# A change to a kernel

A Trainium2 kernel in raw Bass. Each change is traced through the code before it is run; then its result is given, and at the end why.

## The inputs

From the reference program:

~~~python
kernel_name = 'mk_adj_resnorm_d4_adj_r2_ae16e1'
~~~

The reference program's inputs, by name, type and shape:

~~~text
x: float32 [16, 512, 128]
adj: float32 [512, 512]
L0_gnn_alpha_train: float32 [512]
L0_gnn_w: float32 [128, 128]
L0_gnn_d: float32 [128]
L0_gnn_fc_in_w: float32 [128, 128]
L0_gnn_fc_in_b: float32 [128]
L1_gnn_W1: float32 [256, 128]
L1_gnn_b1: float32 [256]
L1_gnn_g1: float32 [256]
L1_gnn_be1: float32 [256]
L1_gnn_W2: float32 [128, 256]
L1_gnn_b2: float32 [128]
L1_gnn_g2: float32 [128]
L1_gnn_be2: float32 [128]
L2_gnn_W: float32 [128, 384]
L3_gnn_W: float32 [128, 128]
L3_gnn_a: float32 [256, 1]
~~~

## The kernel

This version passes the check below. Parts that the changes do not touch are left out, as marked.

~~~python
from contextlib import ExitStack
from math import comb
import concourse.bass as bass
from concourse import mybir
F32 = mybir.dt.float32
F32R = mybir.dt.float32r
BF16 = mybir.dt.bfloat16
ALU = mybir.AluOpType
ACT = mybir.ActivationFunctionType
AX = mybir.AxisListType
P = 128
B, N, D = 16, 512, 128
NT = N // P
STEPS = 8
DT = 1.0 / STEPS
BABY = 3
H, HD = 4, D // 4
# ... lines 18 to 20 left out
CREDIT = 2
def after(b, per, k=None):
    return (b + CREDIT) * per + (per if k is None else k)
def hold(eng, gate):
    eng.sem_inc(gate, 1)
def flat(ap):
    return ap.rearrange("p a b -> p (a b)")
# ... lines 28 to 33 left out
def setup_constants(nc, ctx, m, ins, bank):
    def sb(name, shape, dt=F32):
        return ctx.enter_context(nc.sbuf_tensor(name, shape, dt))
    m.X = sb("X", [P, B, NT, D])
    m.ident = sb("ident", [P, P])
# ... lines 39 to 43 left out
def layer0_setup(nc, ctx, m, ins, bank):
    def keep(name, shape, dt=F32):
        return ctx.enter_context(nc.sbuf_tensor(name, shape, dt))
# ... lines 47 to 51 left out
    with ExitStack() as own:
        def sb(name, shape, dt=F32):
            return own.enter_context(nc.sbuf_tensor(name, shape, dt))
# ... lines 55 to 77 left out
        Y = sb("Y", [P, 2, NT])
# ... lines 79 to 248 left out
        def _(pe):
            def transposes(src, done):
                for q in range(NT):
                    for t in range(NT):
                        last = pe.transpose(bank[q][:, t * P:t * P + P], src[:, t, q * P:q * P + P], m.ident[:])
# ... lines 254 to 267 left out
            for q in range(NT):
                for t in range(NT):
                    last = pe.matmul(bank[7][:, q:q + 1], A1[:, t, q * P:q * P + P], ones[:, 0:1],
# ... lines 271 to 280 left out
            for t in range(NT):
                for q in range(NT):
                    last = pe.matmul(bank[7][:, 8 + t:9 + t], LTf[:, q, t * P:t * P + P], Y[:, 0, q:q + 1],
# ... lines 284 to 291 left out
            for power, (mov, done, ready, freed) in enumerate(((m.LT, t_L2, v_LTl, v_Ahl), (m.L2T, t_L3, v_L2l, v_L2l))):
                pe.wait_ge(ready, NT)
                for q in range(NT):
                    pe.wait_ge(freed, q + 1)
                    for k in range(NT):
                        s = slice(q * P, q * P + P)
                        last = three_pass(pe, bank[q][:], (Lr[0][:, k, s], Lr[1][:, k, s]),
# ... lines 299 to 306 left out
def pairs(eng, steps, depth, step):
    def alive(s):
        return [0 <= s - k < steps for k in range(depth)]
    lead = (depth - 1) + (depth - 1) % 2
    for s in range(lead):
        step(s, s % 2, alive(s), s // 2)
    with eng.Fori(lead // 2, steps // 2) as r:
        for parity in range(2):
            step(r * 2 + parity, parity, [True] * depth, r)
    for s in range(steps, steps + depth - 1):
        step(s, s % 2, alive(s), s // 2)
def tile_of(X, b, t):
    return X[:, bass.ds(b, 1), t].rearrange("p a d -> p (a d)")
def batch_of(X, b):
    return X[:, bass.ds(b, 1)].rearrange("p a t d -> p (a t) d")
def batch_flat(X, b):
    return X[:, bass.ds(b, 1)].rearrange("p a t d -> p (a t d)")
class Norm:
    def __init__(self, nc, ctx, m, name):
# ... lines 326 to 329 left out
        self.gate = ctx.enter_context(nc.semaphore(f"{name}_gate"))
        self.s_stats, self.s_aggr, self.s_eps, self.s_rstd, self.s_x = (
            ctx.enter_context(nc.semaphore(f"{name}_{x}")) for x in ("stats", "aggr", "eps", "rstd", "x"))
# ... lines 333 to 339 left out
    def statistics(self, dve, i, parity, r):
        dve.wait_ge(self.s_eps, i - 1)
        for k in range(4):
            dve.bn_stats(self.stats[parity][:, k], r[:, k]).then_inc(self.s_stats, 1)
        dve.wait_ge(self.s_stats, i * 4 + 4)
        hold(dve, self.gate)
        for k in range(4):
            dve.bn_aggr(self.aggr[parity][:, k], self.stats[parity][:, k]).then_inc(self.s_aggr, 1)
    def root(self, pool, i, parity):
        rstd = self.rstd[parity]
        pool.wait_ge(self.s_aggr, i * 4 + 4)
        pool.wait_ge(self.s_x, (i - 1) * 4)
        hold(pool, self.gate)
        pool.tensor_scalar(rstd[:], self.aggr[parity][:, :, 1], EPS, 1.0, ALU.add, ALU.mult).then_inc(self.s_eps, 1)
        pool.wait_ge(self.s_eps, i + 1)
        pool.tensor_tensor(rstd[:], rstd[:], self.m.neg_half[:, 0:4], ALU.pow).then_inc(self.s_rstd, 1)
    def apply(self, dve, i, parity, r, out):
        dve.wait_ge(self.s_rstd, i + 1)
        for k in range(4):
            dve.tensor_scalar(out(k), r[:, k], self.aggr[parity][:, k, 0:1], self.rstd[parity][:, k:k + 1],
                              ALU.subtract, ALU.mult).then_inc(self.s_x, 1)
def layer0(nc, m, bank):
    GB = 4
    groups = B // GB
    with ExitStack() as own:
        def sb(name, shape, dt=F32):
            return own.enter_context(nc.sbuf_tensor(name, shape, dt))
        def sem(name):
            return own.enter_context(nc.semaphore(name))
# ... lines 369 to 374 left out
        norm = Norm(nc, own, m, "n0")
        gate = sem("gate")
# ... lines 377 to 491 left out
        def _(pe):
# ... lines 493 to 495 left out
            with pe.Fori(0, groups) as g:
                for bb in range(GB):
# ... lines 498 to 500 left out
                    for t in range(NT):
                        last = pe.transpose(psum_y[0][:, t * P:t * P + P], Xf[par][:, t], m.ident[:])
                    last.then_inc(y_ps, 1)
                    pe.wait_ge(x_lo, after(b, 1))
                    for i, mat in ((1, m.LT), (2, m.L2T)):
                        pe.wait_ge(y_lo, after(b - 1, BABY, i + 1))
                        for k in range(NT):
                            last = three_pass(pe, psum_y[i][:], [h[:, k] for h in Xr[par]], [h[:, k] for h in mat],
                                              start=(k == 0), stop=(k == NT - 1))
                        last.then_inc(y_ps, 1)
                    for t in range(NT):
                        pe.wait_ge(y_lo, after(b, BABY))
                        pe.wait_ge(g_sb, after(b, NT, t - 1))
                        for i in range(BABY):
                            last = three_pass(pe, psum_g[t % 2][:, 0:BABY * D],
# ... lines 516 to 518 left out
                for k in range(2 * NT):
# ... lines 520 to 522 left out
                    for q in range(NT):
                        last = three_pass(pe, psum_h[k % 2][:], [h[:, q, t * P:t * P + P] for h in m.L3T],
# ... lines 525 to 530 left out
def layer1(nc, m, ins, bank):
    with ExitStack() as own:
        def sb(name, shape, dt=F32):
            return own.enter_context(nc.sbuf_tensor(name, shape, dt))
# ... lines 535 to 549 left out
def layer1_first(nc, m, ins, bank, W1T, W2T, par1, par2, Hb, st1):
    with ExitStack() as own:
        def sb(name, shape, dt=F32):
            return own.enter_context(nc.sbuf_tensor(name, shape, dt))
        def sem(name):
            return own.enter_context(nc.semaphore(name))
# ... lines 556 to 577 left out
        def _(act):
# ... lines 579 to 582 left out
            def step(s, par, alive, nth):
                if alive[0]:
                    act.wait_ge(a_ps, after(s - 2, 1))
                    act.copy(flat(Xr[par][0][:]), batch_flat(m.X, s)).then_inc(x_hi, 1)
                    act.wait_ge(a_ps, after(s, 1))
                    act.wait_ge(h_ps, after(s - 2, CH))
                    act.copy(agT[par][0][:], bank[par][:]).then_inc(a_hi, 1)
                if alive[1]:
                    b = s - 1
                    for c in range(CH):
                        act.wait_ge(h_ps, after(b, CH, c + 1))
                        act.activation(Hb[:, c, bass.ds(b, 1)].rearrange("p a n -> p (a n)"),
                                       bank[2 + 2 * (1 - par) + c][:], ACT.Identity,
                                       bias=par1[:, 0, c:c + 1]).then_inc(h_sb, 1)
            pairs(act, B, 2, step)
        @block.vector
        def _(dve):
# ... lines 600 to 607 left out
            def step(s, par, alive, nth):
                if alive[0]:
                    dve.wait_ge(x_hi, after(s, 1))
                    dve.tensor_tensor(flat(Xr[par][1][:]), batch_flat(m.X, s), flat(Xr[par][0][:].bitcast(F32)),
                                      ALU.subtract).then_inc(x_lo, 1)
                    dve.wait_ge(a_hi, after(s, 1))
                    dve.tensor_tensor(agT[par][1][:], bank[par][:], agT[par][0][:].bitcast(F32),
                                      ALU.subtract).then_inc(a_lo, 1)
                if alive[1]:
                    b = s - 1
                    for c in range(CH):
                        dve.wait_ge(h_sb, after(b, CH, c + 1))
                        dve.bn_stats(st1[:, c, bass.ds(b, 1)].rearrange("p a n -> p (a n)"),
                                     Hb[:, c, bass.ds(b, 1)].rearrange("p a n -> p (a n)")).then_inc(h_st, 1)
            pairs(dve, B, 2, step)
        @block.tensor
        def _(pe):
# ... lines 625 to 627 left out
            for k, w in enumerate((w1, w2)):
                for c in range(CH):
                    pe.transpose(bank[7][:, (k * CH + c) * P:(k * CH + c + 1) * P], w[:, c], m.ident[:]).then_inc(w_ps, 1)
            def step(s, par, alive, nth):
                if alive[0]:
                    pe.wait_ge(x_lo, after(s, 1))
                    pe.wait_ge(a_lo, after(s - 2, 1))
                    for k in range(NT):
                        last = three_pass(pe, bank[par][:], [h[:, k] for h in Xr[par]], [h[:, k] for h in m.AhT],
                                          start=(k == 0), stop=(k == NT - 1))
                    last.then_inc(a_ps, 1)
                if alive[1]:
                    b = s - 1
                    pe.wait_ge(a_lo, after(b, 1))
                    pe.wait_ge(w_lo, 2)
                    for c in range(CH):
                        pe.wait_ge(h_sb, after(b - 2, CH, c + 1))
                        three_pass(pe, bank[2 + 2 * (1 - par) + c][:], [h[:, c] for h in W1T],
                                   [h[:] for h in agT[1 - par]]).then_inc(h_ps, 1)
            pairs(pe, B, 2, step)
def batch_norm_affine(nc, m, name, st, par, aff, channels):
    with ExitStack() as own:
# ... lines 650 to 653 left out
        root = own.enter_context(nc.semaphore(f"{name}_root"))
# ... lines 655 to 657 left out
        def _(dve):
            for c in range(channels):
                dve.bn_aggr(mv[:, c], st[:, c].rearrange("p b s -> p (b s)")).then_inc(agg, 1)
            dve.wait_ge(root, 2)
            dve.tensor_tensor(aff[:, 0], ve[:], par[:, 1], ALU.mult).then_inc(out, 1)
            dve.wait_ge(out, 1)
            dve.tensor_tensor(ms[:], mv[:, :, 0], aff[:, 0], ALU.mult).then_inc(out, 1)
            dve.wait_ge(out, 2)
            dve.tensor_tensor(aff[:, 1], par[:, 2], ms[:], ALU.subtract).then_inc(out, 1)
        @block.gpsimd
        def _(pool):
            pool.wait_ge(agg, channels)
            pool.tensor_scalar(ve[:], mv[:, :, 1], EPS, 1.0, ALU.add, ALU.mult).then_inc(root, 1)
            pool.wait_ge(root, 1)
            pool.tensor_tensor(ve[:], ve[:], m.neg_half[:, 0:channels], ALU.pow).then_inc(root, 1)
def layer1_second(nc, m, bank, W2T, par2, Hb, aff1, O, st2):
    with ExitStack() as own:
        def sb(name, shape, dt=F32):
            return own.enter_context(nc.sbuf_tensor(name, shape, dt))
        def sem(name):
            return own.enter_context(nc.semaphore(name))
        hf = [sb(f"hf{k}", [P, CH, N]) for k in range(2)]
        hr = [[sb(f"hr{k}{h}", [P, CH, N], F32R) for h in range(2)] for k in range(2)]
        relu = sem("relu"); h_hi = sem("h_high"); h_lo = sem("h_low")
        o_ps = sem("o_in_psum"); o_sb = sem("o_out"); o_st = sem("o_stats")
        block = own.enter_context(nc.Block())
        @block.scalar
        def _(act):
            act.sem_inc(relu, CREDIT * CH)
            act.sem_inc(o_sb, CREDIT)
            def step(s, par, alive, nth):
                if alive[0]:
                    for c in range(CH):
                        act.wait_ge(h_lo, after(s - 2, CH, c + 1))
                        act.activation(hf[par][:, c], Hb[:, c, bass.ds(s, 1)].rearrange("p a n -> p (a n)"), ACT.Relu,
                                       scale=aff1[:, 0, c:c + 1], bias=aff1[:, 1, c:c + 1]).then_inc(relu, 1)
                if alive[1]:
                    b = s - 1
                    act.wait_ge(o_ps, after(b, 1))
                    act.activation(O[:, bass.ds(b, 1)].rearrange("p a n -> p (a n)"), bank[1 - par][:], ACT.Identity,
                                   bias=par2[:, 0, 0:1]).then_inc(o_sb, 1)
            pairs(act, B, 2, step)
        @block.vector
        def _(dve):
# ... lines 702 to 704 left out
            def step(s, par, alive, nth):
                if alive[0]:
                    dve.wait_ge(o_ps, after(s - 2, 1))
                    for c in range(CH):
                        dve.wait_ge(relu, after(s, CH, c + 1))
                        split(dve, hr[par][0][:, c], hr[par][1][:, c], hf[par][:, c], h_hi, after(s, CH, c + 1), h_lo)
                if alive[1]:
                    b = s - 1
                    dve.wait_ge(o_sb, after(b, 1))
                    dve.bn_stats(st2[:, 0, bass.ds(b, 1)].rearrange("p a n -> p (a n)"),
                                 O[:, bass.ds(b, 1)].rearrange("p a n -> p (a n)")).then_inc(o_st, 1)
            pairs(dve, B, 2, step)
        @block.tensor
        def _(pe):
            pe.sem_inc(o_ps, CREDIT)
            def step(s, par, alive, nth):
                pe.wait_ge(o_sb, after(s - 2, 1))
                for c in range(CH):
                    pe.wait_ge(h_lo, after(s, CH, c + 1))
                    last = three_pass(pe, bank[par][:], [h[:, c] for h in W2T], [h[:, c] for h in hr[par]],
                                      start=(c == 0), stop=(c == CH - 1))
                last.then_inc(o_ps, 1)
            pairs(pe, B, 1, step)
def layer1_last(nc, m, bank, O, aff2):
    with ExitStack() as own:
        def sb(name, shape, dt=F32):
            return own.enter_context(nc.sbuf_tensor(name, shape, dt))
        def sem(name):
            return own.enter_context(nc.semaphore(name))
        on = [sb(f"on{k}", [P, N]) for k in range(2)]
        r = [sb(f"r{k}", [P, NT, D]) for k in range(2)]
        norm = Norm(nc, own, m, "n1")
        bn = sem("normed"); t_ps = sem("turned"); res = sem("residual")
        block = own.enter_context(nc.Block())
        @block.scalar
        def _(act):
            act.sem_inc(bn, CREDIT)
            def step(s, par, alive, nth):
                act.wait_ge(t_ps, after(s - 2, 1))
                act.activation(on[par][:], O[:, bass.ds(s, 1)].rearrange("p a n -> p (a n)"), ACT.Identity,
                               scale=aff2[:, 0, 0:1], bias=aff2[:, 1, 0:1]).then_inc(bn, 1)
            pairs(act, B, 1, step)
        @block.tensor
        def _(pe):
            pe.sem_inc(t_ps, CREDIT)
            def step(s, par, alive, nth):
                pe.wait_ge(bn, after(s, 1))
                pe.wait_ge(res, after(s - 2, 1))
                for t in range(NT):
                    last = pe.transpose(bank[par][:, t * P:t * P + P], on[par][:, t * P:t * P + P], m.ident[:])
                last.then_inc(t_ps, 1)
            pairs(pe, B, 1, step)
        @block.gpsimd
        def _(pool):
            norm.credit_pool(pool)
            pairs(pool, B, 1, lambda s, par, alive, nth: norm.root(pool, s + CREDIT, par))
        @block.vector
        def _(dve):
            dve.sem_inc(res, CREDIT)
            norm.credit_dve(dve)
            def step(s, par, alive, nth):
                if alive[0]:
                    dve.wait_ge(t_ps, after(s, 1))
                    dve.wait_ge(norm.s_x, after(s - 2, 4))
                    dve.tensor_tensor(flat(r[par][:]), bank[par][:], batch_flat(m.X, s), ALU.add).then_inc(res, 1)
                    dve.wait_ge(res, after(s, 1))
                    norm.statistics(dve, s + CREDIT, par, r[par])
                if alive[1]:
                    norm.apply(dve, s - 1 + CREDIT, 1 - par, r[1 - par], lambda k: tile_of(m.X, s - 1, k))
            pairs(dve, B, 2, step)
def layer2(nc, m, ins, bank, wide):
    SCALE = float(HD) ** -0.5
    JP = NT // 2
    TILES = H * NT
    with ExitStack() as own:
        def sb(name, shape, dt=F32):
            return own.enter_context(nc.sbuf_tensor(name, shape, dt))
        def sem(name):
            return own.enter_context(nc.semaphore(name))
        W = sb("W", [P, 3 * D])
        Wr = [sb(f"Wr{h}", [P, 2 * D], F32R) for h in range(2)]
        ones = sb("ones_hd", [P, HD])
# ... lines 787 to 796 stand in the diff
        neg = [sb(f"neg{k}", [P, TILES]) for k in range(2)]
        neg_row = [sb(f"neg_row{k}", [TILES, P], F32R) for k in range(2)]
        prob = [[sb(f"prob{k}{h}", [P, 2, N]) for h in range(H)] for k in range(JP)]
        rec = sb("rec", [P, N])
        oT = [sb(f"oT{k}", [P, N]) for k in range(2)]
        r = [sb(f"rb{k}", [P, NT, D]) for k in range(2)]
        norm = Norm(nc, own, m, "n2")
        w_in = sem("w_in"); w_hi = sem("w_high"); w_lo = sem("w_low"); const = sem("const")
        x_f = sem("x_copied")
        x_ps = sem("x_turned"); x_c = sem("xT_out"); x_hi = sem("xT_high"); x_lo = sem("xT_low")
        q_ps = sem("q_in_psum"); q_hi = sem("q_high"); q_lo = sem("q_low")
        k_ps = sem("k_in_psum"); k_hi = sem("k_high"); k_lo = sem("k_low")
        v_ps = sem("v_in_psum"); v_c = sem("v_out")
        stacked = [sem(f"stacked{k}") for k in range(2)]
        s_ps = sem("scores"); s_mx = sem("row_max")
        n_sb = sem("negated"); n_ps = sem("neg_turned"); n_row = sem("neg_row_out")
        row_in = [sem(f"row_in{k}") for k in range(2)]
        t_ps = sem("scores_t"); t_exp = sem("exp_done")
        av = sem("values")
        rcp = sem("reciprocal"); o_n = sem("out_normed"); o_ps = sem("out_turned"); o_r = sem("residual")
        gate = sem("gate")
# ... lines 818 to 823 stand in the diff
        @block.sync
# ... lines 825 to 845 stand in the diff
            norm.credit_pool(pool)
            pool.memset(ones[:], 1.0).then_inc(const, 1)
            for n, (buf, end, value) in enumerate([(b, e, x) for e, x, bufs in
                                                   ((P, 0.0, q_st + k_st), (3 * HD + 1, 1.0, k_st)) for b in bufs]):
                pool.wait_ge(const, n + 1)
                pool.memset(buf[3 * HD:end].bitcast(F32), value).then_inc(const, 1)
            pool.wait_ge(const, 7)
            def step(s, par, alive, nth):
                if alive[0]:
# ... lines 855 to 864 stand in the diff
                act.sem_inc(s, CREDIT)
            act.sem_inc(t_exp, CREDIT * JP * H)
            def step(s, par, alive, nth):
                if alive[0]:
# ... lines 869 to 894 stand in the diff
                dve.sem_inc(s, CREDIT)
            dve.sem_inc(s_mx, CREDIT * TILES)
            norm.credit_dve(dve)
            dve.wait_ge(w_in, 16)
            split(dve, Wr[0][:], Wr[1][:], W[:, 0:2 * D], w_hi, 1, w_lo)
            def row_max(b, par, k):
                dve.wait_ge(s_ps, after(b, TILES, k + 1))
                dve.wait_ge(s_mx, after(b, TILES, k - 1))
                hold(dve, gate)
                dve.tensor_tensor_reduce(out=junk[k % 2][:], in0=score_bank[k % 2][:], in1=m.mask_ij[:, k % NT],
                                         scale=1.0, scalar=3.0 * MASKED, op0=ALU.add, op1=ALU.max,
                                         accum_out=mx[par][:, k:k + 1]).then_inc(s_mx, 1)
            def step(s, par, alive, nth):
                if alive[0]:
# ... lines 909 to 945 stand in the diff
                pe.sem_inc(s, CREDIT)
            pe.sem_inc(s_ps, CREDIT * TILES)
            pe.sem_inc(t_ps, CREDIT * JP * H)
# ... lines 949 to 966 stand in the diff
                pe.wait_ge(t_exp, after(b, JP * H, k - 1))
                for jj in range(2):
                    j = jp * 2 + jj
                    out = wide[k % 2][:, jj * N:jj * N + N]
                    pe.matmul(out, k_st[par][:, h, j * P:j * P + P], q_st[par][:, h], start=True, stop=False)
                    last = pe.matmul(out, m.identb[:], m.mask_ji[:, j], start=False, stop=True)
                last.then_inc(t_ps, 1)
            def values(b, par, jp):
                pe.wait_ge(t_exp, after(b, JP * H, (jp + 1) * H))
                pe.wait_ge(o_n, after(b - 1, 1))
                for jj in range(2):
                    j = jp * 2 + jj
                    for out, stat in ((psO, None), (psD, ones)):
                        for h in range(H):
                            s = slice(h * HD, (h + 1) * HD)
                            last = pe.matmul(out[s, :], v[par][:, j, s] if stat is None else stat[:],
# ... lines 983 to 1033 stand in the diff
        def sb(name, shape, dt=F32):
            return own.enter_context(nc.sbuf_tensor(name, shape, dt))
        def sem(name):
            return own.enter_context(nc.semaphore(name))
        WX = sb("WX", [P, D + 2])
        a_sb = sb("a_sb", [P, 2])
        WT = sb("WT", [P, D])
        ones = sb("ones3", [P, P])
        onesb = sb("onesb", [P, P], BF16)
        wB = [sb(f"wB{k}", [P, P]) for k in range(2)]
        Xf = [sb(f"Xc{k}", [P, NT, D]) for k in range(2)]
        xT = [sb(f"xTc{k}", [P, N]) for k in range(2)]
        Wh = [sb(f"Wh{k}", [P, NT, D + 2]) for k in range(2)]
        s12 = [sb(f"s12{k}", [P, NT, 2]) for k in range(2)]
        s2s = [sb(f"s2s{k}", [P, 2, NT]) for k in range(2)]
        junk = [sb(f"junk3{k}", [P, N], BF16) for k in range(2)]
        mx = [sb(f"mx3{k}", [P, NT]) for k in range(2)]
        em = [sb(f"em{k}", [P, 3, NT]) for k in range(2)]
        dg = [sb(f"dg{k}", [P, NT, P], BF16) for k in range(2)]
        rl = [sb(f"rl{k}", [P, NT, N]) for k in range(2)]
        pr = [sb(f"pr{k}", [P, NT, N]) for k in range(2)]
        rec = [sb(f"rec3{k}", [P, NT]) for k in range(2)]
        r = [sb(f"rc{k}", [P, NT, D]) for k in range(2)]
        norm = Norm(nc, own, m, "n3")
        w_in = sem("w_in"); const = sem("const"); wt_ps = sem("WT_in_psum"); wt_c = sem("WT_out")
        wa_ps = sem("Wa_in_psum"); wa_c = sem("Wa_out"); wb_c = sem("Wa_spread")
        x_f = sem("x_copied")
        x_ps = sem("x_turned"); x_c = sem("xT_out")
        wh_ps = sem("Wh_in_psum"); s_c = sem("s_out"); wh_c = sem("Wh_out")
        ss = sem("s2_scaled")
        s2_ps = sem("s2_rows"); s1_ps = sem("s1_rows")
        s_mx = sem("row_max")
        e_m = sem("max_terms")
        d_g = sem("diagonals")
        relu = sem("relu")
        r_ps = sem("mask_and_rows"); e_s = sem("e_summed")
        ex = sem("exp_done"); av = sem("values")
        rcp = sem("reciprocal")
        res = sem("residual")
        gate = sem("gate")
        half = [bank[3], bank[0]]
        out_bank = [bank[6], bank[7]]
        block = own.enter_context(nc.Block())
        @block.sync
        def _(sp):
            sp.dma_start(WX[:, 0:D], ins["L3_gnn_W"]).then_inc(w_in, 16)
            with nc.allow_non_contiguous_dma(reason="256 words once"):
                sp.dma_start(a_sb[:], ins["L3_gnn_a"].rearrange("(k p) a -> p (k a)", p=P)).then_inc(w_in, 16)
            sp.wait_ge(w_in, 32)
        @block.gpsimd
        def _(pool):
            pool.sem_inc(x_f, CREDIT)
            norm.credit_pool(pool)
            for n, ap in enumerate((ones[:], onesb[:], Wh[0][:, :, D:D + 1], Wh[1][:, :, D:D + 1])):
# ... lines 1088 to 1090 left out
            def step(s, par, alive, nth):
                if alive[0]:
                    pool.wait_ge(x_ps, after(s - 2, 1))
                    pool.wait_ge(norm.s_rstd, s)
                    pool.tensor_copy(flat(Xf[par][:]), batch_flat(m.X, s)).then_inc(x_f, 1)
                if alive[2]:
                    pool.wait_ge(x_f, after(s if alive[0] else B - 1, 1))
                    norm.root(pool, s - 2 + CREDIT, par)
            pairs(pool, B, 3, step)
        @block.scalar
        def _(act):
# ... lines 1102 to 1105 left out
            def step(s, par, alive, nth):
                if alive[0]:
                    act.wait_ge(x_ps, after(s, 1))
                    act.wait_ge(s1_ps, after(s - 2, 1))
                    act.copy(xT[par][:], bank[0][:]).then_inc(x_c, 1)
# ... lines 1111 to 1116 left out
                    act.wait_ge(av, after(s - 2, 1))
                    for k in range(2):
                        act.wait_ge(s_c, after(s, 2, k + 1))
                        act.copy(Wh[par][:, 2 * k:2 * k + 2, 0:D],
                                 half[k][:, 0:2 * (D + 2)].rearrange("p (t d) -> p t d", t=2)[:, :, 0:D]).then_inc(wh_c, 1)
                if alive[1]:
                    b = s - 1
                    act.wait_ge(e_s, after(b, NT))
                    act.activation(flat(pr[1 - par][:]), flat(pr[1 - par][:]), ACT.Exp).then_inc(ex, 1)
            pairs(act, B, 3, step)
        @block.vector
        def _(dve):
            dve.sem_inc(s_c, CREDIT * 2)
            dve.sem_inc(ss, CREDIT * 2)
            dve.sem_inc(s_mx, CREDIT * NT)
# ... lines 1132 to 1136 left out
            norm.credit_dve(dve)
# ... lines 1138 to 1143 left out
            for k in range(2):
                dve.tensor_scalar(wB[k][:], ones[:], WX[:, D + k:D + k + 1], None, ALU.mult).then_inc(wb_c, 1)
            def step(s, par, alive, nth):
                if alive[0]:
                    dve.wait_ge(relu, after(s - 2, NT))
                    dve.wait_ge(e_m, after(s - 2, 3))
                    for k in range(2):
                        dve.wait_ge(wh_ps, after(s, 2, k + 1))
                        dve.tensor_copy(s12[par][:, 2 * k:2 * k + 2],
                                        half[k][:, 0:2 * (D + 2)].rearrange("p (t d) -> p t d", t=2)[:, :, D:]).then_inc(s_c, 1)
                    dve.wait_ge(s_c, after(s, 2))
                    for k, f in enumerate((1.0 - SLOPE, SLOPE)):
                        dve.tensor_scalar(s2s[par][:, k], s12[par][:, :, 1], f, None, ALU.mult).then_inc(ss, 1)
                    dve.wait_ge(s2_ps, after(s, 1))
                    for t in range(NT):
                        dve.wait_ge(s_mx, after(s, NT, t - 1))
                        hold(dve, gate)
                        dve.tensor_tensor_reduce(out=junk[t % 2][:], in0=bank[2][:], in1=m.mask_ij[:, t],
                                                 scale=1.0, scalar=3.0 * MASKED, op0=ALU.add, op1=ALU.max,
                                                 accum_out=mx[par][:, t:t + 1]).then_inc(s_mx, 1)
                if alive[1]:
                    b = s - 1
                    dve.wait_ge(av, after(b - 2, 1))
                    dve.wait_ge(relu, after(b, NT))
                    for j in range(NT):
                        dve.wait_ge(r_ps, after(b, NT, j + 1))
                        dve.scalar_tensor_tensor(out=pr[1 - par][:, j], in0=bank[4 + j % 2][:],
                                                 scalar=s2s[1 - par][:, 1, j:j + 1], in1=rl[1 - par][:, j],
                                                 op0=ALU.add, op1=ALU.add).then_inc(e_s, 1)
                if alive[0]:
                    s1 = s12[par][:, :, 0]
                    dve.wait_ge(s_mx, after(s, NT))
                    dve.tensor_tensor(em[par][:, 0], s1, mx[par][:], ALU.add).then_inc(e_m, 1)
                    dve.wait_ge(e_m, after(s, 3, 1))
                    dve.scalar_tensor_tensor(out=em[par][:, 1], in0=em[par][:, 0], scalar=SLOPE, in1=em[par][:, 0],
                                             op0=ALU.mult, op1=ALU.max).then_inc(e_m, 1)
                    dve.wait_ge(e_m, after(s, 3, 2))
                    dve.wait_ge(d_g, after(s - 2, NT))
                    dve.scalar_tensor_tensor(out=em[par][:, 2], in0=s1, scalar=SLOPE, in1=em[par][:, 1],
                                             op0=ALU.mult, op1=ALU.subtract).then_inc(e_m, 1)
                    dve.wait_ge(e_m, after(s, 3))
                    dve.wait_ge(r_ps, after(s - 2, NT))
                    for t in range(NT):
                        dve.tensor_scalar(dg[par][:, t], m.identb[:], em[par][:, 2, t:t + 1], None,
                                          ALU.mult).then_inc(d_g, 1)
                if alive[2]:
                    b = s - 2
                    dve.wait_ge(av, after(b, 1))
                    dve.wait_ge(res, after(b - 2, NT))
                    for k in range(2):
                        dve.reciprocal(rec[par][:, 2 * k:2 * k + 2],
# ... lines 1195 to 1207 left out
        def _(pe):
# ... lines 1209 to 1218 left out
            def step(s, par, alive, nth):
                if alive[0]:
                    pe.wait_ge(x_f, after(s, 1))
                    pe.wait_ge(wh_c, after(s - 1, 2))
                    for t in range(NT):
                        last = pe.transpose(bank[0][:, t * P:t * P + P], Xf[par][:, t], m.ident[:])
                    last.then_inc(x_ps, 1)
                    pe.wait_ge(x_c, after(s, 1))
                    for t in range(NT):
                        o = (t % 2) * (D + 2)
                        last = pe.matmul(half[t // 2][:, o:o + D + 2], xT[par][:, t * P:t * P + P], WX[:],
# ... lines 1230 to 1236 left out
                if alive[2]:
# ... lines 1238 to 1240 left out
                    for t in range(NT):
                        o = (t % 2) * (D + 2)
                        for j in range(NT):
                            last = pe.matmul(out_bank[t // 2][:, o:o + D + 1], pr[par][:, j, t * P:t * P + P],
# ... lines 1245 to 1267 left out
        bank = [w[:, k * 512:k * 512 + 512] for w in wide for k in range(2)]
# ... lines 1269 to 1298 left out
~~~

## The check

Each version is built for the chip and then run in the instruction-level simulator with its race detector on. The run must end, and the outputs must be finite and agree with the reference within bounds. A version can fail by a data race, a semaphore race, a deadlock, NaN or inf, wrong values, a read of memory that it has not written, or a refusal by the build. The simulator fills memory that was never written with NaN and refuses most reads of bytes that still belong to an earlier tile.

## Change 1, to the kernel above

~~~diff
--- before.py
+++ after.py
@@ -787,10 +787,11 @@
         Xf = [sb(f"Xb{k}", [P, NT, D]) for k in range(2)]
         xT = [sb(f"xT{k}", [P, N]) for k in range(2)]
         xTr = [[sb(f"xT{k}{h}", [P, N], F32R) for h in range(2)] for k in range(2)]
-        qT = [[sb(f"qT{k}{h}", [P, N], F32R) for h in range(2)] for k in range(2)]
-        kT = [[sb(f"kT{k}{h}", [P, N], F32R) for h in range(2)] for k in range(2)]
-        q_st = [sb(f"q_st{k}", [P, H, N], F32R) for k in range(2)]
-        k_st = [sb(f"k_st{k}", [P, H, N], F32R) for k in range(2)]
+        qkT = [sb(f"qkT{k}", [P, 4, N], F32R) for k in range(2)]
+        Q_LO, Q_HI, K_HI, K_LO = range(4)
+        qk_st = [sb(f"qk_st{k}", [P, 2, H, N], F32R) for k in range(2)]
+        q_st = [s[:, 0] for s in qk_st]
+        k_st = [s[:, 1] for s in qk_st]
         v = [sb(f"v{k}", [P, NT, D]) for k in range(2)]
         junk = [sb(f"junk{k}", [P, N], BF16) for k in range(2)]
         mx = [sb(f"mx{k}", [P, TILES]) for k in range(2)]
@@ -818,6 +819,7 @@
         psO, psD = bank[4], bank[5]
         even, odd = bank[6], bank[7]
         score_bank = [odd, even]
+        STACKED = 3 * H * 16
         block = own.enter_context(nc.Block())
         def before(par, nth):
             return nth if par else nth - 1
@@ -825,21 +827,20 @@
         def _(sp):
             sp.dma_start(W[:], ins["L2_gnn_W"]).then_inc(w_in, 16)
             def step(s, par, alive, nth):
-                sp.wait_ge(t_ps, after(s - 2, JP * H))
-                sp.wait_ge(q_lo, after(s, 1))
-                for g, half in enumerate((0, 0, 1)):
-                    for h in range(H):
-                        sp.dma_start(q_st[par][g * HD:(g + 1) * HD, h].bitcast(F32), qT[par][half][h * HD:(h + 1) * HD].bitcast(F32)
-                                     ).then_inc(stacked[par], 16)
-                sp.wait_ge(k_lo, after(s, 1))
-                for g, half in enumerate((0, 1, 0)):
-                    for h in range(H):
-                        sp.dma_start(k_st[par][g * HD:(g + 1) * HD, h].bitcast(F32), kT[par][half][h * HD:(h + 1) * HD].bitcast(F32)
-                                     ).then_inc(stacked[par], 16)
-                sp.wait_ge(n_row, after(s, 1))
-                sp.dma_start(q_st[par][3 * HD:3 * HD + 1].bitcast(F32).rearrange("a h (t p) -> a (h t) p", p=P),
-                             neg_row[par][:].bitcast(F32)).then_inc(row_in[par], 16)
-            pairs(sp, B, 1, step)
+                if alive[0]:
+                    sp.wait_ge(t_ps, after(s - 2, JP * H))
+                    hold(sp, gate)
+                    sp.wait_ge(k_lo, after(s, 1))
+                    for g, (q, k) in enumerate(((Q_HI, K_HI), (Q_HI, K_LO), (Q_LO, K_HI))):
+                        for h in range(H):
+                            sp.dma_start(qk_st[par][g * HD:(g + 1) * HD, :, h].bitcast(F32),
+                                         qkT[par][h * HD:(h + 1) * HD, q:k + 1:k - q].bitcast(F32)
+                                         ).then_inc(stacked[par], 16)
+                if alive[1]:
+                    sp.wait_ge(n_row, after(s - 1, 1))
+                    sp.dma_start(q_st[1 - par][3 * HD:3 * HD + 1].bitcast(F32).rearrange("a h (t p) -> a (h t) p", p=P),
+                                 neg_row[1 - par][:].bitcast(F32)).then_inc(row_in[1 - par], 16)
+            pairs(sp, B, 4, step)
         @block.gpsimd
         def _(pool):
             pool.sem_inc(x_f, CREDIT)
@@ -855,10 +856,10 @@
                     pool.wait_ge(x_ps, after(s - 2, 1))
                     pool.wait_ge(norm.s_rstd, s)
                     pool.tensor_copy(flat(Xf[par][:]), batch_flat(m.X, s)).then_inc(x_f, 1)
-                if alive[2]:
+                if alive[3]:
                     pool.wait_ge(x_f, after(s if alive[0] else B - 1, 1))
-                    norm.root(pool, s - 2 + CREDIT, par)
-            pairs(pool, B, 3, step)
+                    norm.root(pool, s - 3 + CREDIT, 1 - par)
+            pairs(pool, B, 4, step)
         @block.scalar
         def _(act):
             for s in (x_c, q_hi, k_hi, v_c, n_row):
@@ -869,26 +870,27 @@
                     act.wait_ge(x_ps, after(s, 1))
                     act.wait_ge(v_ps, after(s - 2, 1))
                     act.copy(xT[par][:], even[:]).then_inc(x_c, 1)
-                    act.wait_ge(stacked[par], nth * (6 * H * 16))
+                    act.wait_ge(stacked[par], nth * STACKED)
                     act.wait_ge(q_ps, after(s, 1))
-                    act.copy(qT[par][0][:], odd[:]).then_inc(q_hi, 1)
+                    act.copy(qkT[par][:, Q_HI], odd[:]).then_inc(q_hi, 1)
                     act.wait_ge(k_ps, after(s, 1))
-                    act.copy(kT[par][0][:], even[:]).then_inc(k_hi, 1)
-                    act.wait_ge(v_ps, after(s, 1))
-                    act.wait_ge(av, after(s - 2, JP))
-                    act.copy(flat(v[par][:]), odd[:]).then_inc(v_c, 1)
-                if alive[1]:
-                    b = s - 1
+                    act.copy(qkT[par][:, K_HI], even[:]).then_inc(k_hi, 1)
+                if alive[1]:
+                    act.wait_ge(v_ps, after(s - 1, 1))
+                    act.wait_ge(av, after(s - 3, JP))
+                    act.copy(flat(v[1 - par][:]), odd[:]).then_inc(v_c, 1)
+                if alive[2]:
+                    b = s - 2
                     for k in range(JP * H):
                         jp, h = divmod(k, H)
                         act.wait_ge(t_ps, after(b, JP * H, k + 1))
                         act.wait_ge(av, after(b - 1, JP, jp + 1))
                         act.activation(flat(prob[jp][h][:]), wide[k % 2][:], ACT.Exp, scale=SCALE).then_inc(t_exp, 1)
-                if alive[0]:
-                    act.wait_ge(n_ps, after(s, 1))
-                    act.wait_ge(row_in[par], nth * 16)
-                    act.copy(neg_row[par][:], odd[0:TILES, 0:P]).then_inc(n_row, 1)
-            pairs(act, B, 3, step)
+                if alive[1]:
+                    act.wait_ge(n_ps, after(s - 1, 1))
+                    act.wait_ge(row_in[1 - par], before(par, nth) * 16)
+                    act.copy(neg_row[1 - par][:], odd[0:TILES, 0:P]).then_inc(n_row, 1)
+            pairs(act, B, 4, step)
         @block.vector
         def _(dve):
             for s in (x_hi, x_lo, q_lo, k_lo, n_sb, rcp, o_n, o_r):
@@ -909,37 +911,37 @@
                     dve.wait_ge(x_c, after(s, 1))
                     dve.wait_ge(k_ps, after(s - 2, 1))
                     split(dve, xTr[par][0][:], xTr[par][1][:], xT[par][:], x_hi, after(s, 1), x_lo)
-                    dve.wait_ge(q_hi, after(s, 1))
-                    dve.tensor_tensor(qT[par][1][:], odd[:], qT[par][0][:].bitcast(F32), ALU.subtract).then_inc(q_lo, 1)
-                    dve.wait_ge(k_hi, after(s, 1))
-                    dve.tensor_tensor(kT[par][1][:], even[:], kT[par][0][:].bitcast(F32), ALU.subtract).then_inc(k_lo, 1)
+                    for ps, high, low, done, mine in ((odd, Q_HI, Q_LO, q_hi, q_lo), (even, K_HI, K_LO, k_hi, k_lo)):
+                        dve.wait_ge(done, after(s, 1))
+                        dve.tensor_tensor(qkT[par][:, low], ps[:], qkT[par][:, high].bitcast(F32),
+                                          ALU.subtract).then_inc(mine, 1)
+                if alive[3]:
+                    b = s - 3
+                    dve.wait_ge(o_ps, after(b, 1))
+                    dve.wait_ge(norm.s_x, after(b - 2, 4))
+                    dve.tensor_tensor(flat(r[1 - par][:]), even[:], batch_flat(m.X, b), ALU.add).then_inc(o_r, 1)
+                    dve.wait_ge(o_r, after(b, 1))
+                    norm.statistics(dve, b + CREDIT, 1 - par, r[1 - par])
+                if alive[1]:
+                    for k in range(TILES // 2):
+                        row_max(s - 1, 1 - par, k)
+                if alive[3]:
+                    norm.apply(dve, b + CREDIT, 1 - par, r[1 - par], lambda k: tile_of(m.X, b, k))
+                if alive[1]:
+                    for k in range(TILES // 2, TILES):
+                        row_max(s - 1, 1 - par, k)
+                    dve.wait_ge(s_mx, after(s - 1, TILES))
+                    dve.wait_ge(n_ps, after(s - 3, 1))
+                    dve.tensor_scalar(neg[1 - par][:], mx[1 - par][:], -1.0, None, ALU.mult).then_inc(n_sb, 1)
                 if alive[2]:
                     b = s - 2
-                    dve.wait_ge(o_ps, after(b, 1))
-                    dve.wait_ge(norm.s_x, after(b - 2, 4))
-                    dve.tensor_tensor(flat(r[par][:]), even[:], batch_flat(m.X, b), ALU.add).then_inc(o_r, 1)
-                    dve.wait_ge(o_r, after(b, 1))
-                    norm.statistics(dve, b + CREDIT, par, r[par])
-                if alive[0]:
-                    for k in range(TILES // 2):
-                        row_max(s, par, k)
-                if alive[2]:
-                    norm.apply(dve, b + CREDIT, par, r[par], lambda k: tile_of(m.X, b, k))
-                if alive[0]:
-                    for k in range(TILES // 2, TILES):
-                        row_max(s, par, k)
-                    dve.wait_ge(s_mx, after(s, TILES))
-                    dve.wait_ge(n_ps, after(s - 2, 1))
-                    dve.tensor_scalar(neg[par][:], mx[par][:], -1.0, None, ALU.mult).then_inc(n_sb, 1)
-                if alive[1]:
-                    b = s - 1
                     dve.wait_ge(av, after(b, JP))
                     dve.wait_ge(o_n, after(b - 1, 1))
                     dve.reciprocal(rec[:], psD[:]).then_inc(rcp, 1)
                     dve.wait_ge(rcp, after(b, 1))
                     dve.wait_ge(o_ps, after(b - 2, 1))
-                    dve.tensor_tensor(oT[1 - par][:], psO[:], rec[:], ALU.mult).then_inc(o_n, 1)
-            pairs(dve, B, 3, step)
+                    dve.tensor_tensor(oT[par][:], psO[:], rec[:], ALU.mult).then_inc(o_n, 1)
+            pairs(dve, B, 4, step)
         @block.tensor
         def _(pe):
             for s in (x_ps, q_ps, k_ps, v_ps, n_ps, o_ps):
@@ -949,18 +951,19 @@
             pe.sem_inc(av, CREDIT * JP)
             pe.wait_ge(const, 7)
             pe.wait_ge(w_lo, 1)
-            def scores(b, par, k, out_alive):
-                h, t = divmod(k, NT)
+            def scores(b, par, k, alive, of_batch):
+                h, q = divmod(k, NT)
                 if k == 0:
-                    pe.wait_ge(stacked[par], (nth_now[0] + 1) * (6 * H * 16))
+                    pe.wait_ge(stacked[par], (of_batch + 1) * STACKED)
                     pe.wait_ge(v_c, after(b, 1))
                 elif k == 1:
-                    pe.wait_ge(k_lo, after(b, 1))
-                    if out_alive:
+                    if alive[0]:
+                        pe.wait_ge(k_lo, after(b + 1, 1))
+                    if alive[3]:
                         pe.wait_ge(o_r, after(b - 2, 1))
                 else:
                     pe.wait_ge(s_mx, after(b, TILES, k - 1))
-                pe.matmul(score_bank[k % 2][:], q_st[par][0:3 * HD, h, t * P:t * P + P], k_st[par][0:3 * HD, h],
+                pe.matmul(score_bank[k % 2][:], q_st[par][0:3 * HD, h, q * P:q * P + P], k_st[par][0:3 * HD, h],
                           start=True, stop=True).then_inc(s_ps, 1)
             def scores_t(b, par, k):
                 jp, h = divmod(k, H)
@@ -983,51 +986,57 @@
                                              prob[jp][h][:, jj], start=(j == 0), stop=(j == NT - 1),
                                              skip_group_check=True)
                 last.then_inc(av, 1)
-            nth_now = [0]
-            def step(s, par, alive, nth):
-                nth_now[0] = nth
+            ORDER = (["t", "s"] * 6 + ["v"] + ["t", "s"] * 2 + ["s"] * 4 + ["v"] + ["s"] * 4)
+            def step(s, par, alive, nth):
                 if alive[0]:
                     pe.wait_ge(x_f, after(s, 1))
-                    pe.wait_ge(s_mx, after(s - 1, TILES))
+                    pe.wait_ge(s_mx, after(s - 2, TILES))
                     for t in range(NT):
                         last = pe.transpose(even[:, t * P:t * P + P], Xf[par][:, t], m.ident[:])
                     last.then_inc(x_ps, 1)
                     pe.wait_ge(x_lo, after(s, 1))
-                    pe.wait_ge(n_row, after(s - 1, 1))
+                    pe.wait_ge(n_row, after(s - 2, 1))
                     three_pass(pe, odd[:], [h[:, 0:D] for h in Wr], [h[:] for h in xTr[par]]).then_inc(q_ps, 1)
                     three_pass(pe, even[:], [h[:, D:2 * D] for h in Wr], [h[:] for h in xTr[par]]).then_inc(k_ps, 1)
-                    pe.wait_ge(q_lo, after(s, 1))
+                if alive[1]:
+                    if alive[0]:
+                        pe.wait_ge(q_lo, after(s, 1))
+                    else:
+                        pe.wait_ge(n_row, after(s - 2, 1))
                     for t in range(NT):
-                        last = pe.matmul(odd[:, t * P:t * P + P], xT[par][:, t * P:t * P + P], W[:, 2 * D:],
+                        last = pe.matmul(odd[:, t * P:t * P + P], xT[1 - par][:, t * P:t * P + P], W[:, 2 * D:],
                                          start=True, stop=True)
                     last.then_inc(v_ps, 1)
-                if alive[2]:
-                    b = s - 2
+                if alive[3]:
+                    b = s - 3
                     if alive[0]:
                         pe.wait_ge(k_lo, after(s, 1))
+                    elif alive[1]:
+                        pe.wait_ge(s_mx, after(s - 2, TILES))
                     else:
                         pe.wait_ge(s_mx, after(B - 1, TILES))
                         pe.wait_ge(o_r, after(b - 1, 1))
                     pe.wait_ge(o_n, after(b, 1))
                     for t in range(NT):
-                        last = pe.transpose(even[:, t * P:t * P + P], oT[par][:, t * P:t * P + P], m.ident[:])
+                        last = pe.transpose(even[:, t * P:t * P + P], oT[1 - par][:, t * P:t * P + P], m.ident[:])
                     last.then_inc(o_ps, 1)
-                if alive[1]:
-                    pe.wait_ge(row_in[1 - par], (before(par, nth) + 1) * 16)
-                for jp in range(JP):
-                    if alive[1]:
-                        for h in range(H):
-                            scores_t(s - 1, 1 - par, jp * H + h)
-                    if alive[0]:
-                        for k in range(jp * TILES // 2, (jp + 1) * TILES // 2):
-                            scores(s, par, k, alive[2])
-                    if alive[1]:
-                        values(s - 1, 1 - par, jp)
-                if alive[0]:
-                    pe.wait_ge(n_sb, after(s, 1))
-                    pe.wait_ge(s_mx, after(s, TILES))
-                    pe.transpose(odd[0:TILES, 0:P], neg[par][:], m.ident[:]).then_inc(n_ps, 1)
-            pairs(pe, B, 3, step)
+                if alive[2]:
+                    pe.wait_ge(row_in[par], nth * 16)
+                count = dict.fromkeys("tsv", 0)
+                for what in ORDER:
+                    k = count[what]
+                    count[what] += 1
+                    if what == "t" and alive[2]:
+                        scores_t(s - 2, par, k)
+                    if what == "s" and alive[1]:
+                        scores(s - 1, 1 - par, k, alive, before(par, nth))
+                    if what == "v" and alive[2]:
+                        values(s - 2, par, k)
+                if alive[1]:
+                    pe.wait_ge(n_sb, after(s - 1, 1))
+                    pe.wait_ge(s_mx, after(s - 1, TILES))
+                    pe.transpose(odd[0:TILES, 0:P], neg[1 - par][:], m.ident[:]).then_inc(n_ps, 1)
+            pairs(pe, B, 4, step)
 def layer3(nc, m, ins, bank):
     SLOPE = 0.2
     with ExitStack() as own:
~~~

### Trace

1. The diff, hunk by hunk.
 - Allocation: `qT`, `kT` become `qkT[k]` of [P, 4, N]; `q_st`, `k_st` become views `s[:, 0]`, `s[:, 1]` of `qk_st[k]`.
 - `STACKED = 3 * H * 16`.
 - sync: 12 combined DMAs per batch instead of 24; the `neg_row` DMA moves to `alive[1]`; a `hold(sp, gate)`; depth 4.
 - gpsimd: `norm.root` moves from batch s-2 to s-3, depth 4; the `alive[0]` part stays.
 - scalar: v copy and `neg_row` copy move to batch s-1, exp to s-2.
 - vector: row max at s-1, reciprocal and `oT` at s-2, residual and norm at s-3.
 - tensor: v matmul, scores and neg transpose at s-1, `scores_t` and values at s-2, output transpose at s-3; an `ORDER` list interleaves them. Banks `odd`, `even`, `psO`, `psD`, `wide`.

2. Space and shapes. Old `qT`+`kT` are 8 tiles of 2 KiB, 16 KiB; new `qkT` is 2 × 8 KiB, also 16 KiB. `qk_st` is 2 × 16 KiB against 4 × 8 KiB. No growth. Source slices: (1,2) gives `1:3:1` = [1,2]; (1,3) gives `1:4:2` = [1,3]; (0,2) gives `0:3:2` = [0,2]. Each has two entries, matching destination [32, 2, N]. Groups are q high, high, low against k high, low, high, as the removed tuples `(0, 0, 1)` and `(0, 1, 0)` had. Partitions come from dim 0 only, so the DMA rule in the Trainium skill's DMA page about later dims is kept. `Q_LO` is written by the vector `tensor_tensor` and `K_LO` likewise, both before `k_lo` of batch s, on which the DMAs wait; the high halves precede them through `q_hi` and `k_hi`.

3. Counts. Per batch 3 × 4 DMAs × 16 = 192 = `STACKED`. Scalar at s=2 waits `stacked[0] >= 192`, batch 0's total. `scores` for batch 0 at s=1, par 1: `before(1, 0)` = 0, wait 192. For batch 1 at s=2: `before(0, 1)` = 0, wait 192 on `stacked[1]`. `row_in[par] >= nth*16` at s=2 for batch 0: 16. At s=3 for batch 1, nth=1: 16. All agree. The memsets still give 1 + 6 = 7 on `const`.

4. `pairs` with depth 4: lead = 3 + 1 = 4, so prologue s=0..3, loop s=4..15, epilogue s=16..18. At s=3 `alive` is [T, T, T, T]; at s=16 [F, T, T, T]; at s=18 only the last is true. `ORDER` holds 6+2 = 8 "t", 6+2+4+4 = 16 "s", 2 "v", matching JP*H = 8, TILES = 16, JP = 2. The first "v" comes after six "t" and needs four exps, so it can proceed.

5. Sync against tensor. Is there a cycle in `sp.wait_ge(t_ps, after(s - 2, JP * H))`? `scores_t(s-2)` runs in tensor step s and needs `row_in` of batch s-2, issued in sync step s-1. Scores(s-1) in the same tensor step needs stacks issued in sync step s-1. `k_lo` of batch s comes from the head of tensor step s. No cycle there. The added `hold` increments `gate`, on which no printed line waits.

6. Banks in the first trips. Step 1: x transpose into `even`, q into `odd`, k into `even`, then v of batch 0 into `odd` after `q_lo` of batch 1. Scores k=0 into `odd` waits `v_c` of batch 0; k=1 into `even` waits `k_lo` of batch 1. At step 2 the x transpose waits `s_mx` of batch 0 in full, and q waits `n_row` of batch 0. These close. For s=3 the output transpose writes `even` after `k_lo` of batch 3, and scores k=1 waits `o_r` of batch 0.

7. Gpsimd, with values. The retained lines are `pool.wait_ge(norm.s_rstd, s)` and then `tensor_copy(...).then_inc(x_f, 1)`; the root now follows under `if alive[3]` with `s - 3 + CREDIT`. What does `s_rstd` hold at each step? `credit_pool` is left out, but its amount is pinned by the printed lines: `apply` waits `s_rstd >= i + 1` with i = b + 2, that is 3 for batch 0. With a starting credit of 2, batch 0's root brings exactly 3. A credit of 3 would let `apply` read `rstd` before batch 0's root has written it, and the passing version runs clean; a smaller credit would hang it. The start value is 2.

8. Before the change: at s=2 the wait is for 2 and is met by credit, then batch 0's root makes 3; at s=3 the wait is for 3, met. Generally roots 0..s-3 give 2 + (s-2) = s, exactly the count. The wait had no slack.

9. After the change: s=0, 1, 2 wait for 0, 1, 2 and pass, with no root issued. At s=3 the wait is for 3. The only increment of `s_rstd` in the step functions is in `norm.root`, and batch 0's root (i=2) comes later in this same step on this same engine. The value remains 2. Could another engine raise it? `statistics` increments `s_stats` and `s_aggr`, `apply` increments `s_x`; neither touches `s_rstd`. The pool queue blocks on itself.

10. Propagation. `x_f` for batch 3 never comes. Tensor step 3 begins with `pe.wait_ge(x_f, after(3, 1))` = 6, and `x_f` is at 2 + 3 = 5, so tensor stops. Scalar step 3 waits `x_ps` of batch 3, vector step 3 waits `x_c` of batch 3, sync step 3 waits `t_ps` of batch 1. All engines stop in the prologue, whatever the timing.

11. Remaining places met before that stop. `xT[par]` is rewritten at s=2 after `v_ps` of batch 0, whose matmul runs in tensor step 1. `v[1 - par]` waits `av` of batch s-3, its former user. `oT[par]` at s=2 is guarded by `o_ps`. No earlier race shows. The views `q_st` and `k_st` are indexed only in dims they have, and `a h (t p)` merges a contiguous H*N run.

12. Weighing. The stacking, counts and bank handovers close. The unchanged `pool.wait_ge(norm.s_rstd, s)` now asks for a root that the same queue issues after it, from s=3, on every schedule. The forecast is a deadlock in layer 2.

Verdict before the run: it deadlocks (chance of passing: 3 in 100).

### Result

The version failed with a data race.

~~~text
PsumBankConflict: PSUM bank conflict (core 0): Activation READ(bank6) and the earlier PE WRITE(bank6) both use PSUM bank 6, partitions 0-31, and nothing orders them: the earlier instruction is PE instruction #2061 and engine Activation is only synchronized with PE instructions through #2057.
Prior Instruction I-4248 :  PE Matmult out=[dt.float32@bank6_set+384:[[512, 128], [1, 128]]] in=[dt.float32@ident_set:[[128, 128], [1, 128]], dt.float32@Xb1_set+384:[[512, 128], [1, 128]]] start_tensor_calc=True stop_tensor_calc=True is_transpose=True tile_size=(128, 128) tile_position=(0, 0)  update:S[x_turned]++1
Current Instruction I-3123 : ACT TensorCopy wait:S[k_in_psum]>=3 out=[dt.float32r@qkT0_set+1024:[[2048, 128], [1, 512]]] in=[dt.float32@bank6_set:[[512, 128], [1, 512]]]  update:S[k_high]++1
~~~

## Trying a fix

Activation reads bank 6, `even`, into `qkT0_set+1024`: batch 0's `K_HI` copy, waiting `k_in_psum` >= 3. The earlier PE write is the last x transpose of `Xb1`, batch 1, into the same bank. Before the change the transpose waited `s_mx` of batch s-1, behind scores that had waited `k_lo`. Now it waits `after(s - 2, TILES)`, which credit meets at s=1, and step 0 has no scores to wait `k_lo`. Step 6 missed this handover. The transpose needs `k_lo` of batch s-1; that also covers `k_hi` and `q_lo`, while restoring the old `s_mx` wait would hang, those scores now coming later. Steps 8 to 10 hold too: at s=3 `s_rstd` is likely 2 (left-out credit), and the pool waits for 3 before its own root.

~~~diff
--- before.py
+++ after.py
@@ -855,5 +855,6 @@
                 if alive[0]:
                     pool.wait_ge(x_ps, after(s - 2, 1))
-                    pool.wait_ge(norm.s_rstd, s)
+                    if alive[3]:
+                        pool.wait_ge(norm.s_rstd, s - 1)
                     pool.tensor_copy(flat(Xf[par][:]), batch_flat(m.X, s)).then_inc(x_f, 1)
                 if alive[3]:
@@ -991,4 +992,5 @@
                 if alive[0]:
                     pe.wait_ge(x_f, after(s, 1))
+                    pe.wait_ge(k_lo, after(s - 1, 1))
                     pe.wait_ge(s_mx, after(s - 2, TILES))
                     for t in range(NT):
~~~

Batch 0's K copies must finish before the batch 1 transpose. The new wait is met by credit at s=0, and `k_lo` of batch s-1 never depends on tensor step s, so it adds no cycle. The pool wait now asks for 2 at s=3 and 3 at s=4, the roots already issued, and skips the steps without roots, so no negative count arises. The left-out `s_rstd` credit and a further hidden handover are the remaining risks; the other bank waits recount correctly. Chance of passing: 85 in 100.

The patched version passed the check.

The pass confirms that the two hunks together suffice; neither was run alone, and the patched version was not run on a chip. It cures the race and takes the printed-code deadlock away without undoing any part of the change. From s=2 the new `k_lo` wait is already met through scores, so it adds an order only at s=1. The forecast's "the roots already issued" is false for s=3: there the 2 is credit, and no root is issued yet. "Likely" rests on a left-out credit, which step 7 derives.

## Why change 1 failed

The deciding rule is in the Trainium skill's PSUM page: two engines that touch one bank × quadrant need an order between them. What protected these lines before the change was the k == 1 branch of `scores`, which ran in the same tensor step as the k projection, and the `s_mx` wait for batch s-1, whose row maxima follow the `k_lo` subtraction in the vector queue. A chip could be harmed too (not run): it does not arbitrate, so accesses that meet in time can corrupt the read, and a reader that comes after the transpose gets x in place of k.

The second fault, which no run reached, has its own rule: a queue must not wait for an increment that only a later instruction of the same queue brings.

The trace in hindsight. Step 6 went wrong. It listed "x transpose into `even`" for step 1 and closed with "These close", without asking who still read batch 0's k projection there. Putting s = 1 into `pe.wait_ge(s_mx, after(s - 2, TILES))` gives 32 against a credit of 32. Step 11's "No earlier race shows" and step 12's "bank handovers close" repeat the error.

The deadlock of steps 7 to 10 still follows from the printed lines, but it was never seen in a run, since the race in step 1 stopped the simulator first. The patched version does not have it: its wait starts at s = 3 with `s - 1` = 2, which the credit meets, and at s = 4 asks for 3, met by batch 0's root issued at s = 3.

To carry over. When a pipeline stage moves to a later step, list the waits that leave the first step with it. For each PSUM bank or buffer that a step rewrites, check that some remaining order covers its earlier readers, and put in the credit values for the first steps, where a wait may be met before any work is done.
